# A change to a kernel

A Trainium2 kernel in raw Bass. Each change is traced through the code before it is run; then its result is given, and at the end why.

## The inputs

From the reference program:

~~~python
kernel_name = 'mk_conv_seq_d2_conv_nchw192_r2_618e9b'
~~~

The reference program's inputs, by name, type and shape:

~~~text
x: float32 [4, 96, 32, 32]
L0_conv_gamma: float32 [96]
L0_conv_beta: float32 [96]
L0_conv_W_in: float32 [96, 384]
L0_conv_conv_w: float32 [192, 4]
L0_conv_conv_b: float32 [192]
L0_conv_W_xproj: float32 [192, 38]
L0_conv_W_dt: float32 [6, 192]
L0_conv_b_dt: float32 [192]
L0_conv_A_log: float32 [192, 16]
L0_conv_D: float32 [192]
L0_conv_W_out: float32 [192, 96]
L1_conv_bn_gamma: float32 [96]
L1_conv_bn_beta: float32 [96]
L1_conv_qkv_w: float32 [288, 96]
L1_conv_qkv_b: float32 [288]
L1_conv_dm_w: float32 [49, 32, 7, 7]
L1_conv_dm_b: float32 [49]
L1_conv_rel_bias: float32 [49, 6]
L1_conv_proj_w: float32 [96, 96]
L1_conv_proj_b: float32 [96]
L1_conv_c1_w: float32 [384, 96]
L1_conv_c1_b: float32 [384]
L1_conv_c2_w: float32 [96, 384]
L1_conv_c2_b: float32 [96]
~~~

## The kernel

This version passes the check below. Parts that the changes do not touch are left out, as marked.

~~~python
from contextlib import ExitStack
import concourse.bass as bass
from concourse import mybir
import numpy as np
F32 = mybir.dt.float32
BF16 = mybir.dt.bfloat16
ALU = mybir.AluOpType
ACT = mybir.ActivationFunctionType
AX = mybir.AxisListType
B, C, H, W = 4, 96, 32, 32
L = H * W
HALF = L // 2
E_IN, N_ST, RANK, TAPS = 192, 16, 6, 4
PAD = TAPS - 1
E_LO, E_HI = 128, E_IN - 128
PAIR_ROWS = E_HI
# ... lines 17 to 23 stand in the diff
HP = H + 2 * R
IMAGES = B * HEADS
PAIRS = IMAGES // 2
TILES = IMAGES // 4
X4_ROWS = H + 3
DX_ORDER = (R, 0, 1, 2, 4, 5, 6)
# ... lines 30 to 39 left out
def cols(th, n=HALF):
    return slice(th * n, (th + 1) * n)
TILE_ORDER = [("L", 0, 0), ("L", 1, 0), ("H", 0, 0), ("L", 0, 1), ("L", 1, 1), ("H", 0, 1),
              ("L", 2, 0), ("H", 1, 0), ("L", 3, 0), ("L", 2, 1), ("H", 1, 1), ("L", 3, 1)]
N_TILES = len(TILE_ORDER)
UNITS = N_TILES * N_ST
XR_SLOT = (0, 1, 2, 3, 0, 4, 1, 2, 3, 4, 0, 1)
XR_TILES = 5
# ... lines 48 to 57 stand in the diff
    (49, "var", 2, 0), (50, "var", 2, 1), (51, "dt", 4, 0), (52, "dt", 4, 1), (53, "cen", 3, 0), (54, "cen", 3, 1),
    (56, "var", 3, 0), (57, "var", 3, 1), (58, "conv", 6, 0), (62, "conv", 6, 1), (66, "dt", 5, 0), (67, "dt", 5, 1),
    (68, "conv", 7, 0), (72, "conv", 7, 1), (76, "z", 1, 0), (77, "z", 1, 1),
    (79, "xp", 2, 0, 0), (81, "xp", 2, 0, 1), (84, "dt", 6, 0), (85, "dt", 6, 1),
    (86, "z", 2, 0), (87, "z", 2, 1), (88, "conv", 8, 0), (92, "conv", 8, 1), (97, "xp", 3, 0, 0), (99, "xp", 3, 0, 1),
    (101, "dt", 7, 0), (102, "dt", 7, 1), (103, "out", 0, 0), (104, "out", 0, 1), (106, "out", 1, 0),
    (107, "out", 1, 1), (109, "conv", 9, 0), (113, "dt", 8, 0),
    (114, "dt", 8, 1), (115, "conv", 9, 1), (119, "conv", 10, 0), (123, "conv", 10, 1), (128, "xp", 2, 1, 0),
    (130, "xp", 2, 1, 1), (133, "dt", 9, 0), (134, "dt", 9, 1), (135, "conv", 11, 0), (139, "conv", 11, 1),
    (144, "xp", 3, 1, 0), (146, "xp", 3, 1, 1), (149, "dt", 10, 0), (150, "dt", 10, 1), (151, "z", 3, 0),
    (152, "z", 3, 1), (162, "dt", 11, 0), (163, "dt", 11, 1), (166, "z", 4, 0), (167, "z", 4, 1),
# ... lines 69 to 75 stand in the diff
POOL_UNITS = (4, 18, 22, 36, 38, 46, 51, 53, 65, 68, 80, 83, 97, 99, 113, 117, 126, 130, 136, 147, 153, 163, 165, 177,
              181, 185, 189)
B_RING, B_AHEAD, B_LOAD = 2, 4, 4
MID_LAG, LOWEST_LAG = 5, 6
def groups_of(b):
# ... lines 81 to 89 left out
def tile_seqs(t):
    kind, i, d = TILE_ORDER[t]
# ... lines 92 to 94 left out
def mamba(nc, t, x1, early, bn_stats, bc_d):
    with ExitStack() as ctx:
        def sb(name, shape, dt=F32):
            return ctx.enter_context(nc.sbuf_tensor(name, shape, dt))
        def ps(name, shape):
            return ctx.enter_context(nc.psum_tensor(name, shape, F32))
        def sem(name):
            return ctx.enter_context(nc.semaphore(name))
        w_z = sb("w_z", [C, E_IN])
        w_taps = sb("w_taps", [C, TAPS, E_IN])
        w_x = sb("w_x", [128, 2, ROWS])
        w_dt = sb("w_dt", [ROWS, E_IN])
        w_out = sb("w_out", [128, 2, C])
        a_neg = sb("a_neg", [128, 2, N_ST])
        conv_b, b_dt, d_skip = (sb(n, [128, 2]) for n in ("conv_b", "b_dt", "d_skip"))
        norm = sb("norm", [C, 3])
        minus_one = sb("minus_one", [128, 1])
        center = sb("center", [C, 2, C])
# ... lines 113 to 124 stand in the diff
        z = sb("z", [128, L])
        y = sb("y", [128, 3, L])
        dbc = sb("dbc", [ROWS, 4, L])
        st = sb("st", [ROWS - RANK, 4, L], BF16)
        mid = sb("mid", [2 * N_ST, L], BF16)
        c_rep = sb("c_rep", [128, C_RING, L])
        a = sb("a", [128, A_RING, L])
# ... lines 132 to 137 stand in the diff
        loaded = [sem(f"loaded{i}") for i in range(4)]
        set_up = sem("set_up")
        a_exp = sem("a_exp")
        job_done = sem("job_done")
        left_act = sem("left_act")
        left_dve = sem("left_dve")
        squared = sem("squared")
# ... lines 145 to 150 stand in the diff
        st_rest = sem("st_rest")
        st_mid = sem("st_mid")
        st_done = sem("st_done")
        soft_act = sem("soft_act")
        soft = sem("soft")
# ... lines 156 to 159 left out
        spread = sem("spread")
# ... lines 161 to 172 left out
        block = ctx.enter_context(nc.Block())
        def J(*job):
            return JOBS.index(job) + 1
        def bank(*job):
            return f_ps[:, J(*job) % 2, :]
# ... lines 178 to 183 stand in the diff
            return 0 if TILE_ORDER[t][0] == "L" else 1
        @block.sync
        def _(sp):
            def both(column, name):
# ... lines 188 to 201 stand in the diff
                 (w_out[E_HI:128, 1, :], t["W_out"][E_LO:E_IN])] + both(d_skip, "D") +
                [(x1[:, b, :], t["x"][b]) for b in (2, 3)],
            ]
            assert [len(g) for g in groups] == LOADS
            for group, done in zip(groups, loaded):
                for dst, src in group:
                    sp.dma_start(dst, src).then_inc(done, 16)
            for dst, src in early.loads:
                sp.dma_start(dst, src).then_inc(early.loaded, 16)
            def replicate(ring, slot, k, first_row, done):
                kind, i, d = TILE_ORDER[k // N_ST]
# ... lines 213 to 243 left out
        def _(pe):
            def free(n):
                if n > 2:
                    left(pe, n - 2)
            def norm_job(name, b, th):
                n = J(name, b, th)
                free(n)
                if name == "cen":
                    pe.matmul(bank(name, b, th)[0:C, :], center[:, 0, :], x1[:, b, cols(th)], start=True,
# ... lines 253 to 259 stand in the diff
                s = (2 * PAD - j if d else j) + th * HALF
# ... lines 261 to 267 stand in the diff
                else:
                    for part in range(2):
                        mm = pe.matmul(out[E_HI * part:E_HI * part + E_HI, :], w_taps[:, j, E_LO:E_IN],
                                       xn[:, 2 * i + part, s:s + HALF], start=(j == 0), stop=(j == TAPS - 1))
                if j == TAPS - 1:
                    mm.then_inc(job_done, 1)
            def xp_job(b, d, th, part):
                out = bank("xp", b, d, th)[0:ROWS, :]
# ... lines 276 to 285 stand in the diff
            def dt_job(tile, th):
                n = J("dt", tile, th)
# ... lines 288 to 294 stand in the diff
                mm.then_inc(job_done, 1)
            def z_job(g, th):
                n = J("z", g, th)
                free(n)
                tile = group_tiles(g)[0]
                for b, _ in tile_seqs(tile):
                    w = w_z[:, 0:E_LO] if kind_of(tile) == 0 else w_z[:, E_LO:E_IN]
                    mm = pe.matmul(bank("z", g, th)[tile_rows(tile, b), :], w,
                                   xn[:, b, PAD + th * HALF:PAD + th * HALF + HALF], start=True, stop=True)
                mm.then_inc(job_done, 1)
            def out_job(b, th, part):
# ... lines 306 to 315 left out
                mm = pe.matmul(out[0:C, :], w_out[rows, kind_of(tile), :], y[rows, g % 3, cols(th)],
                               start=(part == 0), stop=(part == 1))
                if part == 1:
                    mm.then_inc(job_done, 1)
# ... lines 320 to 331 left out
                    if name == "out" and at == k:
                        out_job(*job, 0)
                    if name == "out" and at + 1 == k and groups_of(job[0])[1] != LAST_GROUP:
                        out_job(*job, 1)
            def spread_b(k):
# ... lines 337 to 347 stand in the diff
                        mm = pe.matmul(bu[rows, k % 2, cols(th)],
                                       pick[:, n:n + 1].to_broadcast([ROWS - RANK, rows.stop - rows.start]),
                                       st[:, seq_slot(b, d), cols(th)], start=True, stop=True)
                mm.then_inc(spread, 1)
            def sum_states(k):
                tile, n = divmod(k, N_ST)
# ... lines 354 to 369 left out
                if n in (SKIP_UNIT, SKIP_UNIT + 1):
                    if tile == 0:
                        pe.wait_ge(d_spread, 2)
                    half = cols(n - SKIP_UNIT)
                    pe.matmul(y_ps[:, half], d_diag[:, kind_of(tile), :], xr_of(tile)[:, half], start=False, stop=False)
                for th in range(2):
                    mm = pe.matmul(y_ps[:, cols(th)], ident[:, :], hc[:, k % HC_RING, cols(th)],
                                   start=(n == 0 and d == 0), stop=(n == N_ST - 1))
                    if k == UNITS - 1:
                        mm.then_inc(summed_last, 1)
# ... lines 380 to 405 stand in the diff
                spread_b(k + 1)
                front(k)
                if k >= SUM_LAG:
                    sum_states(k - SUM_LAG)
            for k in range(UNITS - SUM_LAG, UNITS):
# ... lines 411 to 413 left out
        @block.scalar
        def _(act):
            def leave(job, out, src, func=ACT.Identity, **kw):
                act.wait_ge(job_done, J(*job))
                nc.scalar.activation(out, src, func, **kw).then_inc(left_act, 1)
# ... lines 419 to 438 stand in the diff
                if th == 0 and tile in XR_BEFORE:
                    act.wait_ge(summed, N_ST * XR_BEFORE[tile] + SKIP_UNIT + 2)
                leave(("conv", tile, th), xr_of(tile)[:, cols(th)], bank("conv", tile, th),
                      bias=conv_b[:, kind_of(tile):kind_of(tile) + 1])
            def silu(tile):
                left(act, J("conv", tile, 1))
                nc.scalar.activation(xr_of(tile), xr_of(tile), ACT.Silu).then_inc(xr_ready, 1)
            def xp_left(b, d, th):
                slot = seq_slot(b, d)
                if b >= 2 and th == 0:
                    act.wait_ge(c_stored[slot], 16)
                    act.wait_ge(st_done, SEQS.index((b - 2, d)) + 1)
                    act.wait_ge(job_done, J("dt", tile_of("H", 0, d), 1))
                leave(("xp", b, d, th), dbc[:, slot, cols(th)], bank("xp", b, d, th)[0:ROWS, :], ACT.Copy)
# ... lines 453 to 458 stand in the diff
            def middle(b, d):
                slot, i = seq_slot(b, d), SEQS.index((b, d))
# ... lines 461 to 468 stand in the diff
                    if tile:
                        act.wait_ge(soft, 4 * tile)
                    if tile >= 2:
                        act.wait_ge(exp_done, N_ST * (tile - 1))
                act.wait_ge(job_done, J("dt", tile, th))
                nc.scalar.activation(dt[:, tile % 2, cols(th)], bank("dt", tile, th), ACT.Relu,
                                     bias=b_dt[:, kind:kind + 1])
                nc.scalar.activation(t3[:, cols(th)], bank("dt", tile, th), ACT.Abs, bias=b_dt[:, kind:kind + 1])\
                    .then_inc(left_act, 1)
            def softplus(tile):
                left(act, J("dt", tile, 1))
                nc.scalar.activation(t3[:, :], t3[:, :], ACT.Exp, scale=-1.0).then_inc(soft_act, 1)
                act.wait_ge(soft_act, 4 * tile + 1)
                nc.scalar.activation(t4[:, :], t3[:, :], ACT.Ln, bias=1.0).then_inc(soft_act, 1)
                if tile >= 2:
                    act.wait_ge(bu_done, products_before(N_ST * (tile - 1)))
                nc.scalar.activation(u[:, tile % 2, :], t3[:, :], ACT.Identity, bias=1.0).then_inc(soft_act, 1)
                act.wait_ge(soft_act, 4 * tile + 3)
                nc.scalar.activation(u[:, tile % 2, :], u[:, tile % 2, :], ACT.Identity, bias=minus_one[:, 0:1])\
                    .then_inc(soft_act, 1)
            def z_left(g, th):
# ... lines 490 to 492 left out
                if th == 1:
                    left(act, J("z", g, 1))
                    nc.scalar.activation(z[:, :], z[:, :], ACT.Silu).then_inc(z_ready, 1)
# ... lines 496 to 518 left out
            def decay(k):
                if k >= UNITS:
                    return
                tile, n = divmod(k, N_ST)
                if n == 0:
                    act.wait_ge(soft, 4 * tile + 3)
                if k >= A_RING:
                    act.wait_ge(scanned, k - A_RING + 1)
                nc.scalar.activation(a[:, k % A_RING, :], dt[:, tile % 2, :], ACT.Exp,
                                     scale=a_neg[:, kind_of(tile), n:n + 1]).then_inc(exp_done, 1)
            def copy_b(k):
# ... lines 530 to 534 left out
                nc.scalar.activation(bu[:, k % 2, :], b_rep[:, i % B_RING, :], ACT.Copy).then_inc(b_copied, 1)
            def copy_y(k):
                tile, n = divmod(k - SUM_LAG, N_ST)
                if n == 0 and 0 < tile <= N_TILES and TILE_ORDER[tile - 1][2] == 0:
                    g = 3 * ((tile - 1) // 6) + (tile - 1) % 3
                    act.wait_ge(summed, N_ST * tile)
                    if g >= 3:
                        for b, _ in tile_seqs(group_tiles(g - 3)[0]):
                            act.wait_ge(job_done, J("out", b, 1))
                    nc.scalar.activation(y[:, g % 3, :], y_ps[:, :], ACT.Copy).then_inc(y_copied, 1)
            act.wait_ge(loaded[0], 16 * LOADS[0])
            act.wait_ge(set_up, 1)
            nc.scalar.preload_act_table_set("natural_log_exp_and_others")
# ... lines 548 to 602 stand in the diff
            engine.tensor_tensor(t4[:, :], t4[:, :], u[:, tile % 2, :], ALU.subtract).then_inc(soft, 1)
        def soft_more(engine, eng, tile):
            eng.wait_ge(soft, 4 * tile + 1)
            engine.tensor_tensor(t4[:, :], t4[:, :], t3[:, :], ALU.add).then_inc(soft, 1)
        def soft_sum(engine, eng, tile):
            eng.wait_ge(soft, 4 * tile + 2)
# ... lines 609 to 615 stand in the diff
            def front(k):
                for at, name, *job in PLAN:
                    done = DONE_AT[(name, *job)]
                    if name == "xp" and job[2] == 1:
                        if done + 1 == k:
                            rest(nc.gpsimd, pool, SEQS.index(tuple(job[0:2])))
# ... lines 622 to 634 left out
            def read_out(k):
# ... lines 636 to 639 left out
                nc.gpsimd.tensor_tensor(hc[:, k % HC_RING, :], h[:, k % H_RING, :], c_rep[:, k % C_RING, :],
                                        ALU.mult).then_inc(hc_done, 1)
            def b_product(k):
                if k not in POOL_UNITS:
                    return
                i, tile = POOL_UNITS.index(k), k // N_ST
                pool.wait_ge(soft, 4 * (tile + 1))
# ... lines 647 to 652 stand in the diff
                    read_out(k)
                front(k)
        @block.vector
        def _(dve):
            def add_out(b, th):
                dve.wait_ge(job_done, J("out", b, th))
                nc.vector.scalar_tensor_tensor(out=x1[:, b, cols(th)], in0=bank("out", b, th)[0:C, :], scalar=0.5,
                                               in1=x1[:, b, cols(th)], op0=ALU.mult, op1=ALU.add)\
                    .then_inc(left_dve, 1)
            def gate(g):
                dve.wait_ge(summed, N_ST * (group_tiles(g)[1] + 1))
                dve.wait_ge(z_ready, g + 1)
                nc.vector.tensor_tensor(y[:, g % 3, :], y_ps[:, :], z[:, :], ALU.mult).then_inc(gated, 1)
            def times_b(k):
                tile, n = divmod(k, N_ST)
                if n == 0:
                    dve.wait_ge(soft, 4 * (tile + 1))
                dve.wait_ge(spread, products_before(k + 1))
                nc.vector.tensor_tensor(bu[:, k % 2, :], bu[:, k % 2, :], u[:, tile % 2, :], ALU.mult)\
                    .then_inc(bu_done, 1)
            def scan(k):
                d = TILE_ORDER[k // N_ST][2]
                dve.wait_ge(exp_done, k + 1)
                if k in POOL_UNITS:
                    dve.wait_ge(b_copied, POOL_UNITS.index(k) + 1)
# ... lines 678 to 681 left out
                nc.vector.tensor_tensor_scan(
                    scan_order(h[:, k % H_RING, :], d), scan_order(a[:, k % A_RING, :], d),
                    scan_order(bu[:, k % 2, :], d), 0.0, ALU.mult, ALU.add).then_inc(scanned, 1)
            def front(k):
# ... lines 686 to 688 left out
                tile, n = divmod(k - SUM_LAG + 1, N_ST)
                if n == 0 and 0 < tile <= N_TILES and TILE_ORDER[tile - 1][2] == 1:
                    gate(3 * ((tile - 1) // 6) + (tile - 1) % 3)
            for b in range(B):
                nc.vector.memset(xn[:, b, 0:PAD], 0.0)
# ... lines 694 to 721 stand in the diff
                scan(k)
                front(k)
            dve.wait_ge(scanned, UNITS)
            dve.wait_ge(c_in[(UNITS - 1) % C_RING], 16 * c_loads(UNITS - 1))
            dve.wait_ge(summed, UNITS - HC_RING)
            nc.vector.tensor_tensor(hc[:, (UNITS - 1) % HC_RING, :], h[:, (UNITS - 1) % H_RING, :],
                                    c_rep[:, (UNITS - 1) % C_RING, :], ALU.mult).then_inc(hc_last, 1)
# ... lines 729 to 744 left out
def attention(nc, t, x1, early, bn_stats, scratch):
    scores_d, v_d, o_d = scratch
    with ExitStack() as ctx:
        def sb(name, shape, dt=F32):
            return ctx.enter_context(nc.sbuf_tensor(name, shape, dt))
        def ps(name, shape):
            return ctx.enter_context(nc.psum_tensor(name, shape, F32))
        def sem(name):
            return ctx.enter_context(nc.semaphore(name))
# ... lines 754 to 785 left out
        loaded = sem("l1_loaded")
# ... lines 787 to 790 left out
        job_done = sem("g_done")
        left_act = sem("left_act")
# ... lines 793 to 800 left out
        soft = sem("soft")
# ... lines 802 to 819 left out
        def put_image(eng, image):
# ... lines 821 to 823 left out
            if p >= X4_RING // 2:
                eng.wait_ge(scored, 2 * (p - X4_RING // 2) + 2)
# ... lines 826 to 839 left out
        def left(eng, name):
            mine = [n for n in JOB if by_dve(n) == by_dve(name)]
            eng.wait_ge(left_dve if by_dve(name) else left_act, mine.index(name) + 1)
        @block.sync
        def _(sp):
# ... lines 845 to 851 left out
            def load_weights():
                with nc.allow_non_contiguous_dma(reason="small weights"):
                    for dst, src in second:
                        sp.dma_start(dst, src).then_inc(loaded, 16)
# ... lines 856 to 890 left out
            def load_o(b):
                sp.wait_ge(o_stored, 64 * ((HEADS * b + HEADS - 1) // 4 + 1))
                if b:
                    sp.wait_ge(job_done, JOB["mlp", b - 1, 1])
# ... lines 895 to 920 left out
            for b in range(B):
                for th in range(2):
                    left(sp, ("mlp", b, 8 + th))
                    sp.dma_start(t["out"][b][:, cols(th)], x1[:, b, cols(th)]).then_inc(out_s, 16)
# ... lines 925 to 927 left out
        def _(pe):
# ... lines 929 to 931 left out
            def bank(job):
                return g_ps[:, job % G_BANKS, :]
            def bias(m):
# ... lines 935 to 937 left out
                pe.matmul(bank(n)[0:w.stop - w.start, 0:1], qkv_w[:, w], bn_shift[:, :], start=True,
                          stop=True).then_inc(job_done, 1)
            def qkv(b, i):
# ... lines 941 to 944 left out
                pe.matmul(bank(n)[0:w.stop - w.start, :], qkv_s[:, w], x1[:, b, cols(th)], start=True,
                          stop=True).then_inc(job_done, 1)
            def score(p):
                pe.wait_ge(x4_in[p % 3], 16 * 8 * (p // 3 + 1))
                for th in range(2):
# ... lines 950 to 952 left out
                    for n, (w, rows, y0, dx) in enumerate(taps):
# ... lines 954 to 956 left out
                        for i in range(2):
                            out = sc_ps[64 * i:64 * i + 64, th, :].rearrange("p (y x) -> p y x", x=W)
                            mm = pe.matmul(out[:, 0:height, lo:hi], w[:, dx, :],
                                           x4[0:rows, (2 * p + i) % X4_RING, y:y + height, dx + lo - R:dx + hi - R],
                                           start=(n == 0), stop=(n == len(taps) - 1))
                    mm.then_inc(scored, 1)
            def mlp(b, i):
                n = JOB["mlp", b, i]
                free(n)
                if i < 2:
                    if i == 0:
                        pe.wait_ge(o_in, 16 * (b + 1))
                    pe.matmul(bank(n)[0:C, :], proj_w[:, :], o[:, cols(i)], start=True, stop=True)\
                        .then_inc(job_done, 1)
                elif i < 8:
                    m, th = (i - 2) % 3, (i - 2) // 3
                    left(pe, ("mlp", b, th))
                    pe.matmul(bank(n)[:, :], c1_w[:, 128 * m:128 * m + 128], x1[:, b, cols(th)], start=True,
                              stop=True).then_inc(job_done, 1)
                else:
                    th = i - 8
                    left(pe, ("mlp", b, 4 + 3 * th))
                    for m in range(3):
                        mm = pe.matmul(bank(n)[0:C, :], c2_w[:, m, :], up[:, m, cols(th)], start=(m == 0),
# ... lines 981 to 998 left out
        def _(act):
            def qkv(b, i):
# ... lines 1001 to 1015 left out
                nc.scalar.activation(dst, src, ACT.Identity, bias=qkv_bias[0:rows, m:m + 1],
                                     scale=qkv_scale[0:rows, m:m + 1]).then_inc(left_act, 1)
            def store_scores(p):
                if p == 0:
                    act.wait_ge(rel_ready, 1)
                for th in range(2):
# ... lines 1022 to 1024 left out
                    nc.scalar.activation(sc[:, p % 2, cols(th)], sc_ps[:, th, :], ACT.Identity,
                                         bias=rel[:, p % 3:p % 3 + 1]).then_inc(sc_out, 1)
# ... lines 1027 to 1040 left out
            def mlp(b):
                for i in range(2, 8):
# ... lines 1043 to 1045 left out
                    nc.scalar.activation(up[:, m, cols(th)], g_ps[:, n % G_BANKS, :], ACT.Gelu,
                                         bias=c1_b[:, m:m + 1]).then_inc(left_act, 1)
# ... lines 1048 to 1102 left out
        def _(dve):
# ... lines 1104 to 1118 left out
            def bias(m):
# ... lines 1120 to 1132 left out
            def mlp_out(b, i):
                n = JOB["mlp", b, i]
                bias = proj_b if i < 2 else c2_b
# ... lines 1136 to 1204 left out
class Early:
    def __init__(self, nc, t, ctx):
        def sb(name, shape):
            return ctx.enter_context(nc.sbuf_tensor(name, shape, F32))
        self.qkv_w, self.qkv_b, self.qkv_scale = sb("qkv_w", [C, 3 * C]), sb("qkv_b", [128, 3]), sb("qkv_scale", [128, 3])
        self.bn = sb("bn", [C, 2])
        self.loaded = ctx.enter_context(nc.semaphore("early_loaded"))
# ... lines 1212 to 1215 left out
def program(nc, t):
# ... lines 1217 to 1219 left out
    with ExitStack() as ctx:
        x1 = ctx.enter_context(nc.sbuf_tensor("x1", [C, B, L], F32))
# ... lines 1222 to 1225 left out
def constants():
    center = np.stack([np.eye(C) - 1.0 / C, np.full((C, C), 1.0 / C)], 1)
    q_scale = np.ones((128, 3))
    q_scale[:, 0:2] = np.tile(np.repeat([HD ** -0.5, 1.0], HD), 4)[:, None]
    return {"center": center, "ident": np.eye(128), "pick": np.tile(np.eye(2 * N_ST, N_ST), (3, 1)),
# ... lines 1231 to 1263 left out
~~~

## The check

Each version is built for the chip and then run in the instruction-level simulator with its race detector on. The run must end, and the outputs must be finite and agree with the reference within bounds. A version can fail by a data race, a semaphore race, a deadlock, NaN or inf, wrong values, a read of memory that it has not written, or a refusal by the build. The simulator fills memory that was never written with NaN and refuses most reads of bytes that still belong to an earlier tile. The race detector takes semaphore waits and drains, with what follows from them, as order. Queue order serves between TensorE's matmuls and transposes, except in the row-tile case below; on another engine it does not order a compute instruction's write after an earlier compute instruction's read, whatever the distance. It also counts as data races, when nothing orders them, two engines on one PSUM bank and 32-partition quadrant, reads included; two matmuls from different row tiles of one tiling mode into one bank and quadrant; and two Pool instructions in which different Q7 cores both read or both write the same 16 partitions, the cores being counted from each operand's start partition. A wait on an engine's compute instruction covers its earlier compute instructions. Most reads of SBUF or PSUM bytes last written under another tensor's name are refused, padding included.

## Change 1, to the kernel above

~~~diff
--- before.py
+++ after.py
@@ -17,7 +17,7 @@
 LN_EPS = 1e-5
 A_RING, H_RING, HC_RING, C_RING, SUM_LAG = 4, 4, 4, 4, 3
 ROWS = 3 * 2 * N_ST + RANK
-LOADS = [4, 7, 12, 8]
+LOADS = [2, 9, 12, 8]
 HEADS, HD, WIN = 6, 16, 7
 K2 = WIN * WIN
 R = WIN // 2
@@ -48,10 +48,12 @@
 XR_BEFORE = {4: 0, 6: 1, 7: 2, 8: 3, 9: 5, 10: 4, 11: 6}
 SKIP_UNIT = 2
 STEPS = {"conv": TAPS, "xp": 2, "out": 2}
-FIRST = [("cen", 0), ("var", 0), ("cen", 1), ("var", 1), ("conv", 0), ("conv", 2), ("xp", 0, 0), ("dt", 0),
-         ("conv", 1)]
+START = [("cen", 0, 0), ("cen", 0, 1), ("var", 0, 0), ("var", 0, 1), ("cen", 1, 0), ("cen", 1, 1), ("conv", 0, 0),
+         ("var", 1, 0), ("var", 1, 1), ("conv", 0, 1), ("conv", 2, 0), ("conv", 2, 1), ("xp", 0, 0, 0), ("xp", 0, 0, 1),
+         ("dt", 0, 0), ("dt", 0, 1), ("conv", 1, 0), ("conv", 1, 1)]
+EARLY = 4
 PLAN = [
-    (0, "xp", 1, 0, 0), (2, "xp", 1, 0, 1), (5, "dt", 1, 0), (6, "dt", 1, 1), (7, "conv", 3, 0), (11, "conv", 3, 1),
+    (1, "xp", 1, 0, 0), (3, "xp", 1, 0, 1), (6, "dt", 1, 0), (7, "dt", 1, 1), (7, "conv", 3, 0), (11, "conv", 3, 1),
     (15, "conv", 5, 0), (19, "dt", 2, 0), (20, "dt", 2, 1), (20, "conv", 5, 1), (25, "xp", 0, 1, 0),
     (27, "xp", 0, 1, 1), (29, "conv", 4, 0), (33, "dt", 3, 0), (34, "dt", 3, 1), (35, "conv", 4, 1),
     (40, "xp", 1, 1, 0), (42, "xp", 1, 1, 1), (44, "z", 0, 0), (45, "z", 0, 1), (46, "cen", 2, 0), (47, "cen", 2, 1),
@@ -69,7 +71,7 @@
     (182, "z", 5, 0), (183, "z", 5, 1), (184, "out", 2, 0),
     (185, "out", 2, 1), (187, "out", 3, 0), (188, "out", 3, 1)]
 LAST_GROUP = 5
-JOBS = [f + (th,) for f in FIRST for th in range(2)] + [p[1:] for p in PLAN]
+JOBS = START + [p[1:] for p in PLAN]
 DONE_AT = {p[1:]: p[0] + STEPS.get(p[1], 1) for p in PLAN}
 CONVS = [j[1] for j in JOBS if j[0] == "conv" and j[2] == 0]
 SEQS = [j[1:3] for j in JOBS if j[0] == "xp" and j[3] == 0]
@@ -113,12 +115,12 @@
         ident = sb("ident", [128, 128])
         d_diag = sb("d_diag", [128, 2, 128])
         pick = sb("pick", [ROWS - RANK, N_ST], BF16)
+        pick_f = sb("pick_f", [ROWS - RANK, N_ST])
         xn = sb("xn", [C, B, PAD + L + PAD])
         var = sb("var", [C, L])
         t3, t4 = sb("t3", [128, L]), sb("t4", [128, L])
         conv_w_rows = t3[0:C, 0:TAPS * E_IN].rearrange("p (j e) -> p j e", j=TAPS)
         w_in = t3[0:C, TAPS * E_IN:(TAPS + 1) * E_IN]
-        pick_f = t4[0:ROWS - RANK, 0:N_ST]
         xr = sb("xr", [128, XR_TILES, L])
         dt = sb("dt", [128, 2, L])
         u = sb("u", [128, 2, L])
@@ -132,6 +134,8 @@
         h = sb("h", [128, H_RING, L])
         hc = sb("hc", [128, HC_RING, L])
         b_rep = sb("b_rep", [128, B_RING, L])
+        var_1 = hc[0:C, 0, :]
+        st_left = hc[0:ROWS - RANK, 1, :]
         bu = ps("bu", [128, 2, L])
         y_ps = ps("y_ps", [128, L])
         f_ps = ps("f_ps", [128, 2, HALF])
@@ -145,6 +149,12 @@
         inverse = sem("inverse")
         scaled = sem("scaled")
         normalised = sem("normalised")
+        taps_ready = sem("taps_ready")
+        inverse_half = sem("inverse_half")
+        scaled_half = sem("scaled_half")
+        normal_half = sem("normal_half")
+        relu_half = sem("relu_half")
+        soft_half = sem("soft_half")
         xr_ready = sem("xr_ready")
         c_stored = [sem(f"c_stored{i}") for i in range(4)]
         st_high = sem("st_high")
@@ -178,6 +188,11 @@
         def left(eng, n):
             same = [j for j in JOBS[:n] if (j[0] == "out") == (JOBS[n - 1][0] == "out")]
             eng.wait_ge(left_dve if JOBS[n - 1][0] == "out" else left_act, len(same))
+        def x_ready(eng, t):
+            if t == 2:
+                left(eng, J("conv", 2, 1))
+            else:
+                eng.wait_ge(xr_ready, max(CONVS.index(t), 1))
         def xr_of(t):
             return xr[:, XR_SLOT[t], :]
         def kind_of(t):
@@ -188,14 +203,13 @@
                 return [(column[:, 0:1], t[name][0:E_LO]), (column[0:E_HI, 1:2], t[name][E_LO:E_IN]),
                         (column[E_HI:128, 1:2], t[name][E_LO:E_IN])]
             groups = [
-                [(x1[:, 0, :], t["x"][0]), (center[:, :, :], t["center"]), (norm[:, 0:1], t["gamma"]),
-                 (norm[:, 1:2], t["beta"])],
-                [(x1[:, 1, :], t["x"][1]),
+                [(x1[:, 0, :], t["x"][0]), (center[:, :, :], t["center"])],
+                [(x1[:, 1, :], t["x"][1]), (norm[:, 0:1], t["gamma"]), (norm[:, 1:2], t["beta"]),
                  (conv_w_rows.rearrange("p j e -> p (j e)"), t["conv_w"].to_broadcast([C, TAPS * E_IN])),
                  (w_in, t["W_in"][:, 0:E_IN]), (w_z[:, :], t["W_in"][:, E_IN:])] + both(conv_b, "conv_b"),
                 [(w_x[:, 0, :], t["W_xproj"][0:E_LO]), (w_x[0:E_HI, 1, :], t["W_xproj"][E_LO:E_IN]),
                  (w_x[E_HI:128, 1, :], t["W_xproj"][E_LO:E_IN]), (w_dt[ROWS - RANK:ROWS, :], t["W_dt"]),
-                 (pick_f, t["pick"]), (ident[:, :], t["ident"]), (a_neg[:, 0, :], t["A_log"][0:E_LO]),
+                 (pick_f[:, :], t["pick"]), (ident[:, :], t["ident"]), (a_neg[:, 0, :], t["A_log"][0:E_LO]),
                  (a_neg[0:E_HI, 1, :], t["A_log"][E_LO:E_IN]), (a_neg[E_HI:128, 1, :], t["A_log"][E_LO:E_IN])] +
                 both(b_dt, "b_dt"),
                 [(w_out[:, 0, :], t["W_out"][0:E_LO]), (w_out[0:E_HI, 1, :], t["W_out"][E_LO:E_IN]),
@@ -253,7 +267,8 @@
                               stop=True).then_inc(job_done, 1)
                 else:
                     pe.wait_ge(squared, 2 * b + th + 1)
-                    pe.matmul(bank(name, b, th)[0:C, :], center[:, 1, :], var[:, cols(th)], start=True,
+                    squares = var_1 if b == 1 else var
+                    pe.matmul(bank(name, b, th)[0:C, :], center[:, 1, :], squares[:, cols(th)], start=True,
                               stop=True).then_inc(job_done, 1)
             def conv_job(tile, th, j):
                 kind, i, d = TILE_ORDER[tile]
@@ -261,7 +276,13 @@
                 out = bank("conv", tile, th)
                 if j == 0:
                     free(J("conv", tile, th))
-                    pe.wait_ge(normalised, (i if kind == "L" else 2 * i + 1) + 1)
+                    b = i if kind == "L" else 2 * i + 1
+                    if b >= 2:
+                        pe.wait_ge(normalised, b - 1)
+                    elif tile < 3:
+                        pe.wait_ge(normal_half, 2 * b + th + 1)
+                    else:
+                        pe.wait_ge(normal_half, 2 * b + 2)
                 if kind == "L":
                     mm = pe.matmul(out, w_taps[:, j, 0:E_LO], xn[:, i, s:s + HALF], start=(j == 0),
                                    stop=(j == TAPS - 1))
@@ -276,10 +297,13 @@
                 low, high = tile_of("L", b, d), tile_of("H", b // 2, d)
                 if part == 0:
                     free(J("xp", b, d, th))
-                    pe.wait_ge(xr_ready, CONVS.index(low) + 1)
+                    x_ready(pe, low)
                     pe.matmul(out, w_x[:, 0, :], xr_of(low)[:, cols(th)], start=True, stop=False)
                 else:
-                    pe.wait_ge(xr_ready, CONVS.index(high) + 1)
+                    if high == 2 and b == 0:
+                        left(pe, J("conv", 2, th))
+                    else:
+                        x_ready(pe, high)
                     rows = tile_rows(high, b)
                     pe.matmul(out, w_x[rows, 1, :], xr_of(high)[rows, cols(th)], start=False,
                               stop=True).then_inc(job_done, 1)
@@ -288,7 +312,7 @@
                 free(n)
                 rank = slice(ROWS - RANK, ROWS)
                 for b, d in tile_seqs(tile):
-                    left(pe, J("xp", b, d, 1))
+                    left(pe, J("xp", b, d, th if tile == 0 else 1))
                     w = w_dt[rank, 0:E_LO] if kind_of(tile) == 0 else w_dt[rank, E_LO:E_IN]
                     mm = pe.matmul(bank("dt", tile, th)[tile_rows(tile, b), :], w,
                                    dbc[rank, seq_slot(b, d), cols(th)], start=True, stop=True)
@@ -337,11 +361,17 @@
                 if k >= UNITS or k in POOL_UNITS:
                     return
                 tile, n = divmod(k, N_ST)
-                if n == 0:
+                if n == 0 and tile or k == EARLY:
                     for s in tile_seqs(tile):
                         pe.wait_ge(st_done, SEQS.index(s) + 1)
                 if k >= 2:
                     pe.wait_ge(scanned, k - 1)
+                if k < EARLY:
+                    for th in range(2):
+                        mm = pe.matmul(bu[:, k % 2, cols(th)], pick_f[0:2 * N_ST, n:n + 1].to_broadcast([2 * N_ST, 128]),
+                                       dbc[0:2 * N_ST, 0, cols(th)], start=True, stop=True)
+                    mm.then_inc(spread, 1)
+                    return
                 for th in range(2):
                     for b, d in tile_seqs(tile):
                         rows = tile_rows(tile, b)
@@ -380,26 +410,32 @@
                 if k < UNITS - 1:
                     mm.then_inc(summed, 1)
             pe.wait_ge(loaded[0], 16 * LOADS[0])
-            for name, b in FIRST[0:4]:
-                if name == "cen" and b == 1:
-                    pe.wait_ge(loaded[1], 16 * LOADS[1])
-                for th in range(2):
-                    norm_job(name, b, th)
-            pe.wait_ge(set_up, 3)
-            for tile in (0, 2):
-                for th in range(2):
-                    for j in range(TAPS):
-                        conv_job(tile, th, j)
+            for th in range(2):
+                norm_job("cen", 0, th)
+            for th in range(2):
+                norm_job("var", 0, th)
+            pe.wait_ge(loaded[1], 16 * LOADS[1])
+            for th in range(2):
+                norm_job("cen", 1, th)
+            pe.wait_ge(taps_ready, 2)
+            for j in range(TAPS):
+                conv_job(0, 0, j)
+            for th in range(2):
+                norm_job("var", 1, th)
+            for tile, th in ((0, 1), (2, 0), (2, 1)):
+                for j in range(TAPS):
+                    conv_job(tile, th, j)
             pe.wait_ge(loaded[2], 16 * LOADS[2])
             for th in range(2):
                 for part in range(2):
                     xp_job(0, 0, th, part)
             for th in range(2):
                 dt_job(0, th)
+            pe.wait_ge(relu_half, 2)
             for th in range(2):
                 for j in range(TAPS):
                     conv_job(1, th, j)
-            pe.wait_ge(set_up, 4)
+            pe.wait_ge(set_up, 2)
             spread_b(0)
             pe.wait_ge(loaded[3], 16 * LOADS[3])
             for k in range(UNITS):
@@ -419,20 +455,39 @@
             def xi(b, s):
                 return xn[:, b, PAD + s.start:PAD + s.stop]
             def center_left(b, th):
-                if b >= 1:
-                    act.wait_ge(inverse, b)
+                if b == 3:
+                    act.wait_ge(inverse, 1)
                 leave(("cen", b, th), xi(b, cols(th)), bank("cen", b, th)[0:C, :])
+                if b < 2:
+                    return
                 left(act, J("cen", b, th))
-                if b >= 1:
-                    act.wait_ge(scaled, b)
+                if b == 3:
+                    act.wait_ge(scaled, 1)
                 nc.scalar.activation(var[:, cols(th)], xi(b, cols(th)), ACT.Square).then_inc(squared, 1)
             def variance_left(b, th):
                 leave(("var", b, th), var[:, cols(th)], bank("var", b, th)[0:C, :], ACT.Ln, bias=norm[:, 2:3])
                 if th == 1:
                     left(act, J("var", b, 1))
                     nc.scalar.activation(var[:, :], var[:, :], ACT.Exp, scale=-0.5).then_inc(inverse, 1)
+            def variance_half(b, th):
+                half = (var_1 if b == 1 else var)[:, cols(th)]
+                leave(("var", b, th), half, bank("var", b, th)[0:C, :], ACT.Ln, bias=norm[:, 2:3])
+                left(act, J("var", b, th))
+                nc.scalar.activation(half, half, ACT.Exp, scale=-0.5).then_inc(inverse_half, 1)
+            def affine_half(b, th):
+                act.wait_ge(scaled_half, 2 * b + th + 1)
+                nc.scalar.activation(xi(b, cols(th)), xi(b, cols(th)), ACT.Identity, scale=norm[:, 0:1],
+                                     bias=norm[:, 1:2]).then_inc(normal_half, 1)
+            def soft_half_logs(th):
+                half = cols(th)
+                act.wait_ge(job_done, J("dt", 0, th))
+                nc.scalar.activation(t3[:, half], bank("dt", 0, th), ACT.Abs, bias=b_dt[:, 0:1]).then_inc(left_act, 1)
+                left(act, J("dt", 0, th))
+                nc.scalar.activation(t3[:, half], t3[:, half], ACT.Exp, scale=-1.0).then_inc(soft_act, 1)
+                act.wait_ge(soft_act, 2 * th + 1)
+                nc.scalar.activation(t4[:, half], t3[:, half], ACT.Ln, bias=1.0).then_inc(soft_act, 1)
             def affine(b):
-                act.wait_ge(scaled, b + 1)
+                act.wait_ge(scaled, b - 1)
                 nc.scalar.activation(xi(b, cols(0, L)), xi(b, cols(0, L)), ACT.Identity, scale=norm[:, 0:1],
                                      bias=norm[:, 1:2]).then_inc(normalised, 1)
             def conv_left(tile, th):
@@ -453,6 +508,8 @@
                 if th == 1:
                     left(act, J("xp", b, d, 1))
                     act.dma_start(bc_d[2 * b + d], dbc[0:2 * N_ST, slot, :]).then_inc(c_stored[slot], 16)
+                    if (b, d) == (0, 0):
+                        return
                     if b >= 2:
                         act.wait_ge(spread, products_before(N_ST * (tile_of("H", 0, d) + 1)))
                     nc.scalar.activation(st[:, slot, :], dbc[0:ROWS - RANK, slot, :], ACT.Copy).then_inc(st_high, 1)
@@ -461,8 +518,9 @@
                 act.wait_ge(st_rest, i + 1)
                 if i:
                     act.wait_ge(st_done, i)
-                nc.scalar.activation(st[64:96, slot, :], dbc[64:96, slot, :], ACT.Copy).then_inc(st_mid, 1)
-                nc.scalar.activation(mid[0:32, :], dbc[0:32, slot, :], ACT.Copy).then_inc(st_mid, 1)
+                rest = st_left if i == 0 else dbc[:, slot, :]
+                nc.scalar.activation(st[64:96, slot, :], rest[64:96, :], ACT.Copy).then_inc(st_mid, 1)
+                nc.scalar.activation(mid[0:32, :], rest[0:32, :], ACT.Copy).then_inc(st_mid, 1)
             def dt_left(tile, th):
                 kind = kind_of(tile)
                 if th == 0:
@@ -548,55 +606,62 @@
             for th in range(2):
                 center_left(0, th)
             for th in range(2):
-                variance_left(0, th)
+                variance_half(0, th)
+            act.wait_ge(loaded[1], 16 * LOADS[1])
             for th in range(2):
                 center_left(1, th)
-            affine(0)
-            for th in range(2):
-                variance_left(1, th)
-            affine(1)
+                affine_half(0, th)
             act.wait_ge(loaded[2], 16 * LOADS[2])
             nc.scalar.activation(a_neg[:, :, :], a_neg[:, :, :], ACT.Exp).then_inc(a_exp, 1)
+            conv_left(0, 0)
+            for th in range(2):
+                variance_half(1, th)
+            for th in range(2):
+                affine_half(1, th)
+            conv_left(0, 1)
+            silu(0)
+            for th in range(2):
+                leave(("conv", 2, th), xr_of(2)[:, cols(th)], bank("conv", 2, th), ACT.Silu, bias=conv_b[:, 1:2])
+            nc.scalar.preload_act_table_set("natural_log_exp_and_others")
+            for th in range(2):
+                xp_left(0, 0, th)
+            for th in range(2):
+                soft_half_logs(th)
+            nc.scalar.activation(st[:, 0, :], dbc[0:ROWS - RANK, 0, :], ACT.Copy).then_inc(st_high, 1)
             act.wait_ge(set_up, 3)
-            for tile in (0, 2):
-                for th in range(2):
-                    conv_left(tile, th)
-                silu(tile)
-            nc.scalar.preload_act_table_set("natural_log_exp_and_others")
-            act.wait_ge(set_up, 4)
-            for th in range(2):
-                xp_left(0, 0, th)
-            for th in range(2):
-                dt_left(0, th)
-            softplus(0)
+            for k in range(2):
+                decay(k)
             middle(0, 0)
             for th in range(2):
                 conv_left(1, th)
+            for k in range(2, A_RING - 1):
+                decay(k)
             silu(1)
             nc.scalar.preload_act_table_set("natural_log_exp_and_others")
-            act.wait_ge(set_up, 5)
-            for k in range(A_RING - 1):
-                decay(k)
             for k in range(UNITS):
                 copy_y(k)
                 copy_b(k + 1)
                 decay(k + A_RING - 1)
                 front(k)
         def scale_norm(engine, eng, b):
-            eng.wait_ge(inverse, b + 1)
+            eng.wait_ge(inverse, b - 1)
             engine.tensor_tensor(xn[:, b, PAD:PAD + L], xn[:, b, PAD:PAD + L], var[:, :], ALU.mult)\
                 .then_inc(scaled, 1)
         def rest(engine, eng, i):
             b, d = SEQS[i]
             slot = seq_slot(b, d)
             eng.wait_ge(st_high, i + 1)
+            if i == 0:
+                engine.tensor_tensor(st_left, dbc[0:96, slot, :], st[:, slot, :], ALU.subtract).then_inc(st_rest, 1)
+                return
             eng.wait_ge(c_stored[slot], 16 * (b // 2 + 1))
             engine.tensor_tensor(dbc[0:96, slot, :], dbc[0:96, slot, :], st[:, slot, :], ALU.subtract)\
                 .then_inc(st_rest, 1)
         def lowest(engine, eng, i):
             slot = seq_slot(*SEQS[i])
             eng.wait_ge(st_mid, 2 * i + 2)
-            engine.tensor_tensor(st[0:32, slot, :], dbc[0:32, slot, :], mid[0:32, :], ALU.subtract)\
+            rest = st_left[0:32, :] if i == 0 else dbc[0:32, slot, :]
+            engine.tensor_tensor(st[0:32, slot, :], rest, mid[0:32, :], ALU.subtract)\
                 .then_inc(st_done, 1)
         def soft_lost(engine, eng, tile):
             eng.wait_ge(soft_act, 4 * tile + 4)
@@ -609,7 +674,7 @@
             engine.tensor_tensor(dt[:, tile % 2, :], dt[:, tile % 2, :], t4[:, :], ALU.add).then_inc(soft, 1)
         def dt_times_x(engine, eng, tile):
             eng.wait_ge(soft, 4 * tile + 3)
-            eng.wait_ge(xr_ready, CONVS.index(tile) + 1)
+            x_ready(eng, tile)
             engine.tensor_tensor(u[:, tile % 2, :], dt[:, tile % 2, :], xr_of(tile), ALU.mult).then_inc(soft, 1)
         @block.gpsimd
         def _(pool):
@@ -647,6 +712,14 @@
                 pool.wait_ge(b_in[i % B_RING], 16 * b_loads(i))
                 nc.gpsimd.tensor_tensor(b_rep[:, i % B_RING, :], b_rep[:, i % B_RING, :], u[:, tile % 2, :],
                                         ALU.mult).then_inc(b_times_u, 1)
+            pool.wait_ge(loaded[1], 16 * LOADS[1])
+            for part in range(2):
+                j = slice(2 * part, 2 * part + 2)
+                nc.gpsimd.tensor_tensor(w_taps[:, j, :], conv_w_rows[:, j, :],
+                                        w_in.unsqueeze(1).broadcast_to([C, 2, E_IN]), ALU.mult)\
+                    .then_inc(taps_ready, 1)
+            rest(nc.gpsimd, pool, 0)
+            lowest(nc.gpsimd, pool, 0)
             for k in range(UNITS):
                 b_product(k + B_AHEAD)
                 if k < UNITS - 1:
@@ -694,28 +767,53 @@
                 nc.vector.memset(xn[:, b, PAD + L:], 0.0)
             nc.vector.memset(minus_one[:, :], -1.0)
             nc.vector.memset(norm[:, 2:3], LN_EPS).then_inc(set_up, 1)
-            dve.wait_ge(loaded[1], 16 * LOADS[1])
-            for part in range(2):
-                j = slice(2 * part, 2 * part + 2)
-                nc.vector.tensor_tensor(w_taps[:, j, :], conv_w_rows[:, j, :],
-                                        w_in.unsqueeze(1).broadcast_to([C, 2, E_IN]), ALU.mult)\
-                    .then_inc(set_up, 1)
+            def square(b, th):
+                xc = xn[:, b, PAD + th * HALF:PAD + th * HALF + HALF]
+                left(dve, J("cen", b, th))
+                nc.vector.tensor_tensor((var_1 if b == 1 else var)[:, cols(th)], xc, xc, ALU.mult).then_inc(squared, 1)
+            def scale_half(b, th):
+                xc = xn[:, b, PAD + th * HALF:PAD + th * HALF + HALF]
+                dve.wait_ge(inverse_half, 2 * b + th + 1)
+                nc.vector.tensor_tensor(xc, xc, (var_1 if b == 1 else var)[:, cols(th)], ALU.mult)\
+                    .then_inc(scaled_half, 1)
+            def relu_left(th):
+                dve.wait_ge(job_done, J("dt", 0, th))
+                nc.vector.tensor_scalar(dt[:, 0, cols(th)], bank("dt", 0, th), b_dt[:, 0:1], 0.0, ALU.add, ALU.max)\
+                    .then_inc(relu_half, 1)
+            def soft_first(th):
+                half = cols(th)
+                dve.wait_ge(soft_act, 2 * th + 1)
+                nc.vector.tensor_scalar(u[:, 0, half], t3[:, half], 1.0, None, ALU.add).then_inc(soft_half, 1)
+                dve.wait_ge(soft_half, 3 * th + 1)
+                nc.vector.scalar_tensor_tensor(out=u[:, 0, half], in0=u[:, 0, half], scalar=-1.0, in1=t3[:, half],
+                                               op0=ALU.add, op1=ALU.subtract).then_inc(soft_half, 1)
+                dve.wait_ge(relu_half, th + 1)
+                dve.wait_ge(soft_half, 3 * th + 2)
+                nc.vector.tensor_tensor(dt[:, 0, half], dt[:, 0, half], u[:, 0, half], ALU.subtract)\
+                    .then_inc(soft_half, 1)
+                dve.wait_ge(soft_act, 2 * th + 2)
+                dve.wait_ge(soft_half, 3 * th + 3)
+                nc.vector.tensor_tensor(dt[:, 0, half], dt[:, 0, half], t4[:, half], ALU.add).then_inc(soft, 1)
+                dve.wait_ge(soft, 2 * th + 1)
+                x_ready(dve, 0)
+                nc.vector.tensor_tensor(u[:, 0, half], dt[:, 0, half], xr_of(0)[:, half], ALU.mult).then_inc(soft, 1)
             for b in range(2):
-                scale_norm(nc.vector, dve, b)
+                for th in range(2):
+                    square(b, th)
+                for th in range(2):
+                    scale_half(b, th)
             dve.wait_ge(loaded[2], 16 * LOADS[2])
-            nc.vector.tensor_copy(pick[:, :], pick_f).then_inc(set_up, 1)
+            nc.vector.tensor_copy(pick[:, :], pick_f[:, :]).then_inc(set_up, 1)
             dve.wait_ge(a_exp, 1)
             nc.vector.tensor_scalar(a_neg[:, :, :], a_neg[:, :, :], -1.0, None, ALU.mult).then_inc(set_up, 1)
             dve.wait_ge(loaded[3], 16 * LOADS[3])
             for kind in range(2):
                 nc.vector.tensor_scalar(d_diag[:, kind, :], ident[:, :], d_skip[:, kind:kind + 1], None, ALU.mult)\
                     .then_inc(d_spread, 1)
-            rest(nc.vector, dve, 0)
-            soft_lost(nc.vector, dve, 0)
-            soft_more(nc.vector, dve, 0)
-            soft_sum(nc.vector, dve, 0)
-            dt_times_x(nc.vector, dve, 0)
-            lowest(nc.vector, dve, 0)
+            for th in range(2):
+                relu_left(th)
+            for th in range(2):
+                soft_first(th)
             for k in range(UNITS):
                 if k not in POOL_UNITS:
                     times_b(k)
~~~

### Trace

1. The diff in order.
- `LOADS` becomes `[2, 9, 12, 8]`. `START` replaces `FIRST`, `EARLY = 4` is new, the first `PLAN` entries move, and `JOBS = START + ...` renumbers the jobs and so the banks of `f_ps`.
- `pick_f` becomes an SBUF tensor of its own. `var_1` is `hc` slot 0 and `st_left` is `hc` slot 1.
- Six semaphores are added: `taps_ready`, `inverse_half`, `scaled_half`, `normal_half`, `relu_half`, `soft_half`.
- `x_ready` replaces direct `xr_ready` waits, because tile 2 loses its `silu`.
- The load groups are redistributed.
- PE: conv, xp and dt waits change by half, `spread_b` takes fp32 `dbc` for k < 4, and the prologue is reordered.
- ACT: `variance_half`, `affine_half` and `soft_half_logs` are added, `middle` reads `st_left` for i = 0, and the prologue is reordered.
- Pool: builds `w_taps`, then runs `rest(0)` and `lowest(0)`.
- DVE: `square`, `scale_half`, `relu_left` and `soft_first` replace the whole-tile work of images 0 and 1 and of tile 0.

2. Loads. Group 0 holds x and center, which is 2. Group 1 holds x, gamma, beta, conv_w, w_in and w_z plus three for `conv_b`, which is 9. Both match. Gamma is first read in `affine_half`, after ACT's `act.wait_ge(loaded[1], 16 * LOADS[1])`. `pick_f` adds 64 bytes per partition, so space is no concern.

3. Job order. PE issues cen0 twice, var0 twice, cen1 twice, conv(0,0), var1 twice, conv(0,1), conv 2 twice, xp twice, dt twice, conv 1 twice. That is `START`. ACT's `left_act` increments come in the same order: `center_left(0)`, `variance_half(0)`, `center_left(1)`, `conv_left(0,0)`, `variance_half(1)`, `conv_left(0,1)`, the two tile 2 leaves, `xp_left`, the Abs in `soft_half_logs`, then `conv_left(1)`. The counts in `left` therefore mean what they name.

4. Counters.
- `set_up` now has three increments: the norm memset, pick and a_neg. PE waits for 2 and ACT for 3, which fits.
- `squared`: DVE gives 1 to 4, and images 2 and 3 continue from 5.
- `inverse`, `scaled` and `normalised` start at image 2, and the waits for an image's own count use `b - 1`.
- `xr_ready`: `CONVS` begins 0, 2, 1, 3. Tile 0 waits for 1, tile 1 for 2, tile 3 for 3, and tile 2 uses `left`. These match the increments.
- `soft_act` ends tile 0 at 4 and `soft` at 4, as later tiles assume. `decay(0)` waits for `soft` 3, the third increment being `dt` half 1, so both halves are ready.

5. Is the prologue free of a cycle? PE's conv(0,0) needs `taps_ready` from Pool and `normal_half` 1 from ACT. The latter needs `scaled_half` from DVE, and DVE's `scale_half(0, 0)` needs only `inverse_half` 1. For image 1, the var jobs need `squared` 3 and 4, which DVE reaches before anything later. DVE's `a_exp` wait is met by ACT after `affine_half(0, 1)`. PE's `relu_half` 2 needs DVE's two `relu_left`, whose inputs are dt jobs already issued. No cycle appears.

6. Dependencies of `soft_first`. Each in-place step waits on its predecessor through `soft_half` 3·th+1, +2, +3. `t4` is awaited by `soft_act` 2·th+2, and `x_ready(dve, 0)` covers `xr`. The arithmetic is (e+1)−1−e, then relu minus that loss plus ln. The steps close.

7. The dt banks have a new second reader. For th = 0 and 1 ACT runs:
`act.wait_ge(job_done, J("dt", 0, th))`
`nc.scalar.activation(t3[:, half], bank("dt", 0, th), ACT.Abs, ...)`
DVE runs:
`dve.wait_ge(job_done, J("dt", 0, th))`
`nc.vector.tensor_scalar(dt[:, 0, cols(th)], bank("dt", 0, th), ...)`
Jobs dt(0,0) and dt(0,1) are numbers 15 and 16, so the banks are `f_ps` 1 and 0. Each is 512 fp32, one 2 KiB bank over 128 partitions. Before, ACT did both the Relu and the Abs on this bank, so only one engine read it.

8. Does anything order those two reads? ACT's read would have to wait on `relu_half`, but only PE and `soft_first` wait on it. DVE's read would have to wait on `left_act` or `soft_act`. DVE's waits before `relu_left(0)` are the square and scale ones, `loaded[2]`, `a_exp` 1 and `loaded[3]`. `a_exp` comes long before Abs on ACT, and DVE's `soft_act` wait comes only in `soft_first`, after both relus. In the other direction, ACT's `set_up` 3 wait comes after Abs and signals an instruction before the relu. PE's dt(0,1) job waits on `free` for job 14, an xp job, so it adds nothing. The two reads are unordered in both halves.

9. Does reading alone count? The Trainium skill's PSUM page says that ScalarE and VectorE on one bank and quadrant at once raise a collision, read against read included, and that the readers can get wrong data. The check counts reads too. The suspicion stands.

10. `spread_b`'s `k == EARLY` wait. Unit 4 is in `POOL_UNITS`, so the function returns before the `st_done` wait, and unit 5 reads `st` with no direct wait. PE does run `sum_states(0)` at k = 3, ahead of `spread_b(5)` at k = 4. That reads `hc` written by Pool's `read_out(0)`, which follows `lowest` on Pool. The wait in `sum_states` lies in left-out lines. If it names `hc_done`, it covers `lowest`, so this stays undecided.

11. Reuse of `hc` slot 1. Pool's `lowest(0)` reads `st_left[0:32]`, and Pool's `read_out(1)` writes slot 1. Queue order does not order that write after the read. A chain through `scanned` 2 rests on `exp_done` 2, that is `decay(1)`, and on PE's `spread_b(1)`, neither of which waits on `st_done`. `read_out`'s own waits are left out, so this is a likely second race, not a certain one. ACT's reads of `st_left` are covered, since `lowest` waited for `st_mid` 2.

12. Early spread operands. `pick_f[0:32, n]` selects row n, `dbc` slot 0 was awaited through `left` in `dt_job`, and `loaded[2]` was awaited. Both operands are fp32, and the output is one bank per half. This closes.

13. Weighing. The certain fault is step 7: ACT and DVE read one bank of `f_ps` after the same `job_done` count with no order between them, twice in the prologue. The `hc` slot 1 reuse comes later and is only probable. No deadlock or value error was found ahead of them. The forecast is a data race, namely the PSUM bank conflict on the tile 0 dt banks.

Verdict before the run: it fails with a data race (chance of passing: 5 in 100).

### Result

The version failed with a data race.

~~~text
PsumBankConflict: PSUM bank conflict (core 0): Activation READ(f_ps) and the earlier DVE READ(f_ps) both use PSUM bank 7, partitions 0-31, and nothing orders them: the earlier instruction is DVE instruction #23 and engine Activation is only synchronized with DVE instructions through #18.
Prior Instruction I-4352 : DVE TensorScalarPtr wait:S[job_done]>=15 out=[dt.float32@dt_set:[[2048, 128], [1, 512]]] in=[dt.float32@f_ps_set+512:[[1024, 128], [1, 512]], dt.float32@b_dt_set:[[2, 128], [1, 1]], 0] op0=AluOpType.add reverse0=False op1=AluOpType.max reverse1=False apply_transpose=False is_tensor_scalar_addr=False is_scalar_tensor_tensor=False is_tensor_tensor_scan=False negate_second_output=False  update:S[relu_half]++1
Current Instruction I-2411 : ACT Activation wait:S[job_done]>=15 out=[dt.float32@t3_set:[[1024, 128], [1, 512]]] in=[dt.float32@f_ps_set+512:[[1024, 128], [1, 512]], dt.float32@b_dt_set:[[2, 128], [1, 1]], 1, 0] func=ActivationFunctionType.Abs  update:S[left_act]++1
  Fi
~~~

## Trying a fix

Step 7 found this fault. ACT's Abs and DVE's `TensorScalarPtr` both wait only for `job_done` 15, job dt(0,0), and read `f_ps+512` in bank 7. ACT knows DVE only through #18; the relu is #23. Steps 10 and 11 are mended too: likely gaps at `k == EARLY` and `hc` slot 1.

~~~diff
--- before.py
+++ after.py
@@ -362,5 +362,5 @@
                     return
                 tile, n = divmod(k, N_ST)
-                if n == 0 and tile or k == EARLY:
+                if n == 0 and tile or k == EARLY + 1:
                     for s in tile_seqs(tile):
                         pe.wait_ge(st_done, SEQS.index(s) + 1)
@@ -721,4 +721,5 @@
             rest(nc.gpsimd, pool, 0)
             lowest(nc.gpsimd, pool, 0)
+            pool.wait_ge(st_done, 1)
             for k in range(UNITS):
                 b_product(k + B_AHEAD)
@@ -778,5 +779,5 @@
                     .then_inc(scaled_half, 1)
             def relu_left(th):
-                dve.wait_ge(job_done, J("dt", 0, th))
+                left(dve, J("dt", 0, th))
                 nc.vector.tensor_scalar(dt[:, 0, cols(th)], bank("dt", 0, th), b_dt[:, 0:1], 0.0, ALU.add, ALU.max)\
                     .then_inc(relu_half, 1)
~~~

Each relu now waits for the `left_act` count of the Abs on its bank, and `relu_half` 2 still guards PE's reuse. ACT's Abs, Exp and Ln need nothing from the relus, so no cycle arises. Unit 5 now waits for `st_done` 1, and Pool waits for `lowest` before `hc` is rewritten; no counts change. The remaining risk is a hidden race resting on left-out waits. Chance of passing: 77 in 100.

The patched version passed the check.

The run confirms that the patched version passes, in the simulator and not on a chip. Making each relu wait for its Abs cures the conflict and keeps the relu on DVE, but gives up their overlap. `soft_first(0)` also waits for the second Abs, since both relus precede it. PE's `relu_half` wait still guards the bank's reuse. The `EARLY + 1` and `st_done` hunks rest on gaps suspected at left-out waits, so neither is proven needed.

## Why change 1 failed

The rule comes from the check: two engines on one PSUM bank and quadrant must be ordered, reads included. PE's matmul precedes both reads but orders neither against the other. In the kernel before the change, `dt_left` did Relu and Abs on ACT alone.

A chip is exposed too: the Trainium skill's PSUM page reports ScalarE and VectorE reads of one bank and quadrant, when they overlap, raising `PSUM_COLLISION` and returning mostly wrong data.

The trace in hindsight. The forecast was right, by the real cause: steps 7 to 9 hold and decide the case. The half 1 collision (job 16, `f_ps` slot 0) follows from the same lines but is not in the printed message.

Step 11, on `hc` slot 1 between `lowest` and `read_out(1)`, rested on left-out waits, and the failing run does not settle it. The patched version adds `pool.wait_ge(st_done, 1)` before Pool's loop, which orders that write after the read; that the wait was needed is likely.

Step 10 also rested on left-out lines. The patched version moves the wait to `k == EARLY + 1`, so unit 5 takes it before reading `st`.

To carry over. When a change puts accesses to one PSUM bank and 32-partition quadrant on two engines, look for waits or a drain that order one access after the other, directly or through a chain. Waiting for the same matmul does not order two readers, and two overlapping reads collide as well.
